# A change to a kernel

A Trainium2 kernel in raw Bass. Each change is traced through the code before it is run; then its result is given, and at the end why.

## The inputs

From the reference program:

~~~python
kernel_name = 'mk_sandwich_d1_jaxref_r4_72d827'
_drawn_inputs = setup_inputs
def setup_inputs(seed: int=0):
    np.random.seed(seed)
    _w = jnp.asarray
    def _L0_attn_setup():
        import jax, jax.numpy as jnp
        import numpy as np
        D_MODEL = 256
        NUM_HEADS = 16
        D_H = D_MODEL // NUM_HEADS
        BATCH, SEQ = (4, 512)
        key = jax.random.key(seed)
        kx, kq, kk, kv, ko = jax.random.split(key, 5)
        sigma = (2.0 / (D_MODEL + D_MODEL)) ** 0.5
        def trunc(k):
            return jax.random.truncated_normal(k, -3.0, 3.0, (D_MODEL, D_MODEL), dtype=jnp.float32) * sigma
        return {'x': jax.random.normal(kx, (BATCH, SEQ, D_MODEL), dtype=jnp.float32), 'Wq': trunc(kq), 'Wk': trunc(kk), 'Wv': trunc(kv), 'Wo': trunc(ko)}
    _L0_attn_in = _L0_attn_setup()
    def _L0_ffn_setup():
        import jax, jax.numpy as jnp
        import numpy as np
        ALPHA = 1.702
        LIMIT = 7.0
        TOP_K = 2
        key = jax.random.key(seed)
        ks = jax.random.split(key, 4)
        B, S, H, E, I = (2, 256, 256, 8, 512)
        return {'hidden_states': jax.random.normal(ks[0], (B, S, H), jnp.float32), 'router_weight': jax.random.normal(ks[1], (E, H), jnp.float32), 'router_bias': jnp.zeros((E,), jnp.float32), 'gate_up_proj': jax.random.normal(ks[2], (E, H, 2 * I), jnp.float32) * 0.02, 'gate_up_bias': jnp.zeros((E, 2 * I), jnp.float32), 'down_proj': jax.random.normal(ks[3], (E, I, H), jnp.float32) * 0.02, 'down_bias': jnp.zeros((E, H), jnp.float32)}
    _L0_ffn_in = _L0_ffn_setup()
    _d = {'L0_attn_x': _L0_attn_in['x'], 'L0_attn_Wq': _L0_attn_in['Wq'], 'L0_attn_Wk': _L0_attn_in['Wk'], 'L0_attn_Wv': _L0_attn_in['Wv'], 'L0_attn_Wo': _L0_attn_in['Wo'], 'L0_ffn_router_weight': _L0_ffn_in['router_weight'], 'L0_ffn_router_bias': _L0_ffn_in['router_bias'], 'L0_ffn_gate_up_proj': _L0_ffn_in['gate_up_proj'], 'L0_ffn_gate_up_bias': _L0_ffn_in['gate_up_bias'], 'L0_ffn_down_proj': _L0_ffn_in['down_proj'], 'L0_ffn_down_bias': _L0_ffn_in['down_bias']}
    _x0 = _d['L0_attn_x']
    _d['L0_attn_x'] = jax.random.normal(jax.random.fold_in(jax.random.key(seed), 1), (8, 1024, 256), dtype=_x0.dtype)
    del _x0
    return _d
def setup_inputs(seed=0):
    import zlib
    import numpy as np
    out = dict(_drawn_inputs(seed))
    spreads = {'L0_ffn_router_bias': (0.0, 0.486),
     'L0_ffn_gate_up_bias': (0.0, 0.1),
     'L0_ffn_down_bias': (0.0, 0.1)}
    factors = {}
    for name, (base, spread) in spreads.items():
        noise = np.random.default_rng([zlib.crc32(name.encode()), seed]).standard_normal(out[name].shape)
        drawn = base * np.exp(spread * noise) if base else spread * noise
        out[name] = jnp.asarray(drawn.astype(out[name].dtype))
    for name, factor in factors.items():
        out[name] = (out[name] * factor).astype(out[name].dtype)
    return out
~~~

## The kernel

This version passes the check below. Parts that the changes do not touch are left out, as marked.

~~~python
from contextlib import ExitStack
import concourse.bass as bass
from concourse import mybir
ALU = mybir.AluOpType
ACT = mybir.ActivationFunctionType
AX = mybir.AxisListType
F32 = mybir.dt.float32
BF16 = mybir.dt.bfloat16
I32 = mybir.dt.int32
U32 = mybir.dt.uint32
P = 128
QUAD = 32
B, S, D = 8, 1024, 256
T = B * S
H, DH = 16, 16
KT = D // P
HALF = 512
NB = HALF // P
SB = S // P
PARTS = 3
E, I = 8, 512
TOPK = 2
KI = I // P
NBIAS = E * 2 * I // P
EPS = 1e-5
SCALE = DH ** -0.5
ALPHA, LIMIT = 1.702, 7.0
# ... lines 28 to 33 stand in the diff
SPARE = 12
ENTRIES = TILES + 4
def opening_stage(nc, const32, const16, c32, c16, gate_up_bias, down_bias, bias_parts, consts_in):
    with ExitStack() as ctx:
# ... lines 38 to 41 left out
        bias_in, rest_ready, part_ready, parts_out = (ctx.enter_context(nc.semaphore(n)) for n in (
            "bias_in", "bias_rest", "bias_part", "bias_parts_out"))
        block = ctx.enter_context(nc.Block())
        @block.sync
        def _(sp):
            sp.dma_start(c32[:], const32).then_inc(consts_in, 16)
            sp.dma_start(c16_in[:], const16).then_inc(consts_in, 16)
            sp.dma_start(b_in[0:NBIAS], gate_up_bias.rearrange("e (a p) -> (e a) p", p=P)).then_inc(bias_in, 16)
            sp.dma_start(b_in[NBIAS:], down_bias.rearrange("e (a p) -> (e a) p", p=P)).then_inc(bias_in, 16)
            sp.wait_ge(part_ready, PARTS)
            sp.dma_start(bias_parts, b_part[:]).then_inc(parts_out, 16)
            sp.wait_ge(parts_out, 16)
        @block.vector
        def _(dve):
            dve.wait_ge(consts_in, 32)
            dve.tensor_copy(c16[:], c16_in[:]).then_inc(consts_in, 1)
            dve.wait_ge(bias_in, 32)
            dve.tensor_copy(b_part[:, 0], b_in[:]).then_inc(part_ready, 1)
            dve.wait_ge(part_ready, 1)
            dve.tensor_tensor(b_rest[:], b_in[:], b_part[:, 0], ALU.subtract).then_inc(rest_ready, 1)
            dve.wait_ge(rest_ready, 1)
            dve.tensor_copy(b_part[:, 1], b_rest[:]).then_inc(part_ready, 1)
            dve.wait_ge(part_ready, 2)
            dve.tensor_tensor(b_part[:, 2], b_rest[:], b_part[:, 1], ALU.subtract).then_inc(part_ready, 1)
            dve.wait_ge(consts_in, 33)
def first_stage(nc, x, wq_t, wk_t, wv_t, qk_parts, v_aug, consts):
# ... lines 68 to 70 left out
    with ExitStack() as ctx:
        def sb(name, shape, dt=F32):
            return ctx.enter_context(nc.sbuf_tensor(name, shape, dt))
        def sem(name):
            return ctx.enter_context(nc.semaphore(name))
        w_qk = sb("w_qk", [P, KT, 2 * D])
        w_v = sb("w_v", [P, KT, D])
        xin = sb("xin", [P, 2, NB, D])
        xn = sb("xn", [P, 2, NB, D])
        stats = sb("a_stats", [P, NB, 6])
        pad = sb("a_pad", [P, 1])
        mv = sb("a_mv", [P, NB, 2])
        var = sb("a_var", [P, NB])
        rstd = sb("a_rstd", [P, NB])
# ... lines 85 to 91 left out
        weights_in = sem("weights_in")
        x_in = [sem(f"x_in{u}") for u in range(2)]
        stats_ready, mv_ready, var_ready, rstd_ready = (sem("a_" + n) for n in ("stats", "mv", "var", "rstd"))
# ... lines 95 to 97 left out
        out_done = [sem(f"a_out{u}") for u in range(2)]
# ... lines 99 to 101 left out
        block = ctx.enter_context(nc.Block())
        @block.sync
        def _(sp):
            for u in range(2):
                sp.dma_start(xin[:, u], x_t[0, u]).then_inc(x_in[u], 16)
            for j, w in enumerate((wq_t, wk_t)):
                sp.dma_start(w_qk[:, :, j * D:(j + 1) * D], w.rearrange("(k p) n -> p k n", p=P)).then_inc(weights_in, 16)
            sp.dma_start(w_v[:], wv_t.rearrange("(k p) n -> p k n", p=P)).then_inc(weights_in, 16)
            def store(b, u):
                sp.wait_ge(part3, b * 8 + 4 * u + 4 + 2)
                for z in range(PARTS):
                    for m in range(4):
                        sp.dma_start(qk_t[b, u, z, m // 2, m % 2], parts[:, u, z, m]).then_inc(out_done[u], 16)
                sp.wait_ge(v_ready, b * 2 + u + 2)
                sp.dma_start(v_t[b, u], vout[:, u].rearrange("p h c d -> p h (c d)")).then_inc(out_done[u], 16)
            with sp.Fori(0, B - 1) as b:
                for u in range(2):
                    sp.wait_ge(xn_ready, b * 2 + u + 1)
                    sp.dma_start(xin[:, u], x_t[b + 1, u]).then_inc(x_in[u], 16)
                    store(b, u)
            for u in range(2):
                store(B - 1, u)
            for u in range(2):
                sp.wait_ge(out_done[u], (B + 1) * STORES * 16)
        @block.vector
        def _(dve):
# ... lines 128 to 159 left out
        def _(act):
# ... lines 161 to 193 left out
        def _(pool):
            def root(n):
                pool.wait_ge(mv_ready, n + 1)
                pool.tensor_tensor(var[:], mv[:, :, 1], consts["eps"], ALU.add).then_inc(var_ready, 1)
                pool.wait_ge(var_ready, n + 1)
                pool.tensor_tensor(rstd[:], var[:], consts["power"], ALU.pow).then_inc(rstd_ready, 1)
            def third(n, u):
                for m in range(4):
                    pool.wait_ge(part2, n * 4 + m + 1)
                    pool.tensor_tensor(parts[:, u, 2, m], rest[:, m % 2], parts[:, u, 1, m],
                                       ALU.subtract).then_inc(part3, 1)
            pool.sem_inc(part3, 2)
            root(0)
            root(1)
            third(0, 0)
            with pool.Fori(0, B - 1) as b:
                for u in range(2):
                    root(b * 2 + 2 + u)
                    third(b * 2 + 1 + u, 1 - u)
            third(STEPS - 1, 1)
        @block.tensor
        def _(pe):
# ... lines 216 to 249 left out
def attention_stage(nc, qk_parts, v_aug, o_t, ident_b, mask_qk, mask_kq, load_expert):
    HEADS, QUADS = B * H, B * H // 4
    SETS, AHEAD = 3, 6
# ... lines 253 to 260 left out
    with ExitStack() as ctx:
        def sb(name, shape, dt=F32):
            return ctx.enter_context(nc.sbuf_tensor(name, shape, dt))
        def sem(name):
            return ctx.enter_context(nc.semaphore(name))
# ... lines 266 to 274 left out
        pad = sb("b_pad", [P, 2])
# ... lines 276 to 279 left out
        rows_in = [sem(f"rows_in{s}") for s in range(SETS * 4)]
        ones, carried = sem("b_ones"), sem("b_carried")
# ... lines 282 to 294 left out
        block = ctx.enter_context(nc.Block())
        @block.sync
        def _(sp):
            def load(n, slot):
                at = 0
                for z, often in ((0, 3), (1, 2), (2, 1)):
                    rows = slice(at, at + often * DH)
# ... lines 302 to 322 left out
        def _(pool):
            def rows(n, slot):
                pool.wait_ge(rows_sb, n + 1)
                pool.wait_ge(carried, n + 1)
                pool.tensor_tensor(pad[:, 1:2], pad[:, 0:1], pad[:, 0:1], ALU.add).then_inc(carried, 1)
                pool.dma_start(qs[ROWS:ROWS_M, slot], mrow[:]).then_inc(rows_in[slot], 16)
            pool.memset(pad[:, 0:1], 0.0).then_inc(carried, 1)
            pool.wait_ge(carried, 1)
            pool.memset(ks[ROWS:ROWS_M], -1.0).then_inc(ones, 1)
            pool.wait_ge(ones, 1)
            def low(n, par):
                pool.wait_ge(s_mhi, n + 1)
                pool.tensor_tensor(mpart[:, 1], rmax[:, par], mpart[:, 0], ALU.subtract).then_inc(s_mlo, 1)
            with pool.Fori(0, LOOP) as i:
                for d in range(SETS * 4):
                    low(i * SETS * 4 + d, d % 2)
                    rows(i * SETS * 4 + d, d)
            for n in range(LOOP * SETS * 4, HEADS):
                low(n, n % 2)
                rows(n, n % (SETS * 4))
        @block.vector
        def _(dve):
# ... lines 345 to 397 left out
        def _(act):
# ... lines 399 to 428 left out
        def _(pe):
# ... lines 430 to 490 left out
            for s in range(4):
                pe.wait_ge(rows_in[s], 16)
# ... lines 493 to 498 left out
class Marks:
    def __init__(self, sem, start):
        self.sem, self.start, self.n = sem, start, 0
    def on(self, instruction):
        instruction.then_inc(self.sem, 1)
        self.n += 1
    def wait(self, engine):
# ... lines 506 to 514 stand in the diff
        def sb(name, shape, dt=F32):
            return ctx.enter_context(nc.sbuf_tensor(name, shape, dt))
        def sem(name):
            return ctx.enter_context(nc.semaphore(name))
# ... lines 519 to 522 left out
        o_in = sb("o_in", [P, 2, KT, HALF])
        rd_in = sb("rd_in", [P, 2, KT, HALF])
        on = sb("on", [P, KT, HALF])
        xin = sb("c_xin", [P, 2, NB, D])
# ... lines 527 to 533 stand in the diff
        var = sb("c_var", [P, 2, NB])
        rstd = sb("c_rstd", [P, 2, NB])
        pad = sb("c_pad", [P, 16])
# ... lines 537 to 540 left out
        ex = sb("ex", [P, NB, E])
        total = sb("total", [P, NB])
        rtotal = sb("rtotal", [P, NB])
        at_f = sb("at_f", [P, NB, TOPK])
        hot = sb("hot", [P, NB, TOPK, E])
        sel = sb("sel", [P, NB + 1, E], BF16)
        pos = sb("pos", [P, NB, E])
# ... lines 548 to 554 stand in the diff
        n_tiles = sb("n_tiles", [P, E])
        upto = sb("upto", [P, E, E])
        ends = sb("ends", [P, E])
        step = sb("step", [P, E])
# ... lines 559 to 568 stand in the diff
        ps_k = ctx.enter_context(nc.psum_tensor("ps_k", [P, HALF], F32))
        weights_in, rd_ready = sem("c_weights_in"), sem("c_rd_ready")
# ... lines 571 to 573 left out
        chain_a, chain_b = sem("chain_a"), sem("chain_b")
        on_ready, w_ps, mv_ready, var_ready, rstd_ready, x1_ready, h_ready, h_free = (sem("c_" + n) for n in (
# ... lines 576 to 581 stand in the diff
        scattered = [sem(f"c_scattered{u}") for u in range(2)]
        o_v = o_t.rearrange("(b t q) (s z d) (u c) -> b u t z q s d c", b=B, t=KT, s=4, z=2, u=2)
        den_v = o_t.rearrange("q (s r) t -> (q s) r t", s=4)[:, DH]
        rd_v = rden.rearrange("(b t h) (u c) -> b u t h c", b=B, t=KT, u=2)
        x_v = x.rearrange("b (u c p) d -> b u p c d", u=2, p=P)
        x1_v = x1.rearrange("(b u c p) d -> b u p c d", b=B, u=2, p=P)
        ps_rv = ps_r[:, 0:NB * E].rearrange("p (c e) -> p c e", e=E)
        ps_kv = ps_k[:, 0:NB * E].rearrange("p (c e) -> p c e", e=E)
        block = ctx.enter_context(nc.Block())
        @block.sync
        def _(sp):
            for k in range(2):
                sp.dma_start(den[:, k * HALF:(k + 1) * HALF], den_v[:, k * HALF:(k + 1) * HALF]).then_inc(den_in[k], 16)
            sp.dma_start(w_o[:], wo_t.rearrange("(k p) n -> p k n", p=P)).then_inc(weights_in, 16)
            sp.dma_start(w_r[:], router_t.rearrange("(k p) n -> p k n", p=P)).then_inc(weights_in, 16)
            sp.dma_start(bias_r[:], router_bias.rearrange("(a e) -> a e", a=1).broadcast_to([P, E])).then_inc(weights_in, 16)
# ... lines 598 to 600 left out
            def load_rden(b, u):
                for t in range(KT):
                    sp.dma_start(rd_in[:, u, t], rd_v[b, u, t].unsqueeze(1).broadcast_to([H // KT, DH, HALF])).then_inc(loads[u], 16)
            def load_x(b, u):
                sp.dma_start(xin[:, u], x_v[b, u]).then_inc(x_loads[u], 16)
# ... lines 606 to 631 left out
            for k in range(SPARE // NB):
                sp.dma_start(xs[DUMMY + k * NB * P:DUMMY + (k + 1) * NB * P, :].rearrange("(c p) d -> p c d", p=P),
                             zeros[:]).then_inc(zeros_out, 16)
            sp.wait_ge(zero_at_ready, 1)
            for u in range(2):
                sp.wait_ge(scattered[u], B * NB * TOPK * 16)
            for e in range(E):
                row = sp.value_load(zero_at[0:1, e:e + 1], min_val=0, max_val=E * REGION - P)
                sp.dma_start(xs[bass.ds(row, P), :], zeros[:, 0]).then_inc(zeros_out, 16)
            for u in range(2):
                sp.wait_ge(stored[u], (B + 1) * 16)
            sp.wait_ge(zeros_out, (E + SPARE // NB) * 16)
        @block.vector
        def _(dve):
# ... lines 646 to 649 left out
            dve.memset(zeros[:], 0.0).then_inc(zeroed, 1)
            for u in range(2):
                dve.sem_inc(stored[u], 16)
            for k in range(2):
                dve.wait_ge(den_in[k], 16)
# ... lines 655 to 660 stand in the diff
            def moments(mark, src, k):
                for c in range(NB):
                    last = dve.bn_stats(stats[:, k, c], src(c))
                mark.on(last)
                mark.wait(dve)
# ... lines 666 to 668 left out
                last.then_inc(mv_ready, 1)
            def choose(n, mark):
                dve.wait_ge(r_ps, n + 1)
                mark.on(dve.tensor_tensor(logits[:], ps_rv, bias_r[:].unsqueeze(1).broadcast_to([P, NB, E]), ALU.add))
                mark.wait(dve)
# ... lines 674 to 677 left out
                mark.wait(dve)
                dve.tensor_tensor(diff[:], top[:], top[:, :, 0:1].broadcast_to([P, NB, E]), ALU.subtract).then_inc(ex_in, 1)
# ... lines 680 to 682 left out
                mark.wait(dve)
                mark.on(dve.tensor_copy(at_f[:], top_at[:, :, 0:TOPK]))
                mark.wait(dve)
# ... lines 686 to 689 left out
                mark.wait(dve)
                dve.tensor_tensor(sel[:, 0:NB], hot[:, :, 0], hot[:, :, 1], ALU.add).then_inc(sel_ready, 1)
            def place(n, u, mark):
                dve.wait_ge(ex_ready, n + 1)
                mark.on(dve.reduce_sum(total[:], ex[:], AX.X))
# ... lines 695 to 702 stand in the diff
                mark.on(dve.tensor_tensor(base, base, ps_k[:, NB * E:(NB + 1) * E], ALU.add))
                for k in range(TOPK):
                    last = dve.tensor_tensor(prod[:, :, k], hot[:, :, k], pos[:], ALU.mult)
                mark.on(last)
# ... lines 707 to 713 stand in the diff
                dve.wait_ge(w_ps, n + 1)
                moments(a, lambda c: ps_w[:, u, c], 0)
                dve.wait_ge(mv_ready, n * 2 + 1)
                dve.tensor_scalar(minus[:], mv[:, 0, :, 0], -1.0, None, ALU.mult).then_inc(minus_ready, 1)
# ... lines 718 to 728 left out
                if before:
                    choose(n - 1, r)
                    place(n - 1, 1 - u, r)
                    assert r.n == CHAIN_B, r.n
# ... lines 733 to 739 stand in the diff
            turn(0, 0, ahead=0, before=False)
            with dve.Fori(0, B - 1) as b:
# ... lines 742 to 747 left out
            dve.wait_ge(chain_b, STEPS * CHAIN_B)
            dve.tensor_copy(zero_at[:], base).then_inc(zero_at_ready, 1)
            mark = Marks(chain_b, STEPS * CHAIN_B)
            mark.on(dve.tensor_tensor(count[:], base, consts["region"], ALU.subtract))
            mark.wait(dve)
            mark.on(dve.tensor_tensor(above[:], count[:].unsqueeze(2).broadcast_to([P, E, T // P]),
                                      consts["tile_at"][:, 0:T // P].unsqueeze(1).broadcast_to([P, E, T // P]), ALU.is_gt))
            mark.wait(dve)
            mark.on(dve.reduce_sum(n_tiles[:], above[:], AX.X))
            mark.wait(dve)
# ... lines 758 to 760 left out
            mark.wait(dve)
            mark.on(dve.reduce_sum(ends[:], upto[:], AX.X))
            mark.wait(dve)
            mark.on(dve.tensor_tensor(past[:], ends[:].unsqueeze(1).broadcast_to([P, ENTRIES, E]),
                                      consts["tile"].unsqueeze(2).broadcast_to([P, ENTRIES, E]), ALU.is_le))
            mark.wait(dve)
            mark.on(dve.tensor_tensor(moved[:], past[:], step[:].unsqueeze(1).broadcast_to([P, ENTRIES, E]), ALU.mult))
            mark.on(dve.reduce_sum(entry[:, 1], past[:], AX.X))
            mark.wait(dve)
# ... lines 770 to 784 stand in the diff
            act.preload_act_table(ACT.Exp)
            def exponentials(n):
                act.wait_ge(ex_in, n + 1)
                act.activation(ex[:], diff[:], ACT.Exp).then_inc(ex_ready, 1)
            def turn(n, u, before=True):
                act.wait_ge(minus_ready, n + 1)
                for c in range(NB):
                    last = act.activation(y[:, c], ps_w[:, u, c], ACT.Identity, bias=minus[:, c:c + 1])
                last.then_inc(centred, 1)
                if before:
                    exponentials(n - 1)
                act.wait_ge(t_ps, n + 1)
                act.activation(h_t[:], ps_t[:], ACT.Copy).then_inc(t_ready, 1)
            turn(0, 0, before=False)
            with act.Fori(0, B - 1) as b:
                turn(b * 2 + 1, 1)
                turn(b * 2 + 2, 0)
            turn(STEPS - 1, 1)
            exponentials(STEPS - 1)
        @block.gpsimd
        def _(pool):
            def root(n, k):
                pool.wait_ge(mv_ready, n * 2 + k + 1)
                pool.tensor_tensor(var[:, k], mv[:, k, :, 1], consts["eps"], ALU.add).then_inc(var_ready, 1)
                pool.wait_ge(var_ready, n * 2 + k + 1)
                pool.tensor_tensor(rstd[:, k], var[:, k], consts["power"], ALU.pow).then_inc(rstd_ready, 1)
# ... lines 811 to 813 left out
                    pool.tensor_tensor(pad[:, 4 + u:5 + u], consts["row"], consts["row"], ALU.add)
# ... lines 815 to 840 left out
        def _(pe):
# ... lines 842 to 874 left out
            with pe.Fori(0, B - 1) as b:
                turn(b * 2 + 1, 1)
# ... lines 877 to 883 stand in the diff
    with ExitStack() as ctx:
        def sb(name, shape, dt=F32):
# ... lines 886 to 892 stand in the diff
        bias_gu = sb("bias_gu", [P, E, 2 * I])
# ... lines 894 to 902 left out
        ps_y = ctx.enter_context(nc.psum_tensor("ps_y", [P, 2, HALF], F32))
        x_in = [sem(f"d_x_in{u}") for u in range(2)]
        xt_ps, xt_ready, gu_ps, gate_ready, sig_ready, up_ready, mid_ready, act_ready, ht_ps, ht_ready, y_ps, y_ready = (
            sem("d_" + n) for n in ("xt_ps", "xt_ready", "gu_ps", "gate_ready", "sig_ready", "up_ready", "mid_ready",
                                    "act_ready", "ht_ps", "ht_ready", "y_ps", "y_ready"))
# ... lines 908 to 914 stand in the diff
                to, of = bias_gu[:, e, half * I:(half + 1) * I], ps_g[:, e % 2, half]
                copy = engine.tensor_copy(to, of) if half else engine.activation(to, of, ACT.Copy)
                copy.then_inc(bias_taken[half], 1)
        block = ctx.enter_context(nc.Block())
        @block.sync
        def _(sp):
            def slots(j):
                return sp.value_load(table[0:1, 0, bass.ds(j, 1)], min_val=0, max_val=DUMMY + (SPARE - 1) * P)
            def load(j, u):
                sp.dma_start(xin[:, u], xs[bass.ds(slots(j), P), :]).then_inc(x_in[u], 16)
# ... lines 925 to 945 stand in the diff
                dve.wait_ge(bias_taken[k], E)
            def gate_of(n, u):
                e = dve.value_load(table[0:1, 1, bass.ds(n, 1)], min_val=0, max_val=E - 1)
                bias = bias_gu[:, bass.ds(e, 1)]
                dve.wait_ge(gu_ps, 2 * n + 1)
                dve.tensor_tensor(raw[:, 0], ps_g[:, u, 0], bias[:, 0, 0:I], ALU.add).then_inc(gate_taken, 1)
# ... lines 952 to 957 stand in the diff
                    n = j + u
                    bias = gate_of(n, u)
                    dve.wait_ge(gu_ps, 2 * n + 2)
                    dve.tensor_tensor(raw[:, 1], ps_g[:, u, 1], bias[:, 0, I:2 * I], ALU.add).then_inc(up_taken, 1)
                    dve.wait_ge(up_taken, n + 2)
                    dve.tensor_scalar(up[:], raw[:, 1], LIMIT, -LIMIT, ALU.min, ALU.max).then_inc(up_ready, 1)
                    dve.wait_ge(up_ready, n + 1)
                    dve.wait_ge(gate_ready, n + 1)
                    dve.scalar_tensor_tensor(mid[:], up[:], 1.0, gate[:, u], ALU.add, ALU.mult).then_inc(mid_ready, 1)
# ... lines 967 to 972 stand in the diff
            act.preload_act_table(ACT.Sigmoid)
            def rows(n, u):
                act.wait_ge(xt_ps, n + 1)
                act.activation(x_t[:, u], ps_x[:], ACT.Copy).then_inc(xt_ready, 1)
            def sigmoid(n, u):
                act.wait_ge(gate_ready, n + 1)
                act.activation(sig[:, u], gate[:, u], ACT.Sigmoid, scale=ALPHA).then_inc(sig_ready, 1)
# ... lines 980 to 983 left out
            with act.Fori(0, TILES // 2) as i:
                j = i * 2
                for u in range(2):
                    n = j + u
                    act.wait_ge(ht_ps, n + 1)
                    act.activation(h_t[:, u], ps_h[:], ACT.Copy).then_inc(ht_ready, 1)
# ... lines 990 to 997 stand in the diff
                return pe.value_load(table[0:1, 1, bass.ds(n, 1)], min_val=0, max_val=E - 1)
            def gate_or_up(n, u, e, half, first=False):
                if not first:
# ... lines 1001 to 1010 left out
            pe.wait_ge(biases_in, 2 * PARTS * 16)
            for k in range(2 * E):
                if k >= 4:
                    pe.wait_ge(bias_taken[k % 2], (k - 4) // 2 + 1)
                pe.matmul(ps_g[:, k // 2 % 2, k % 2], consts["ones_b"][0:3 * QUAD], b_gu[0:3 * QUAD, k // 2, k % 2 * I:(k % 2 + 1) * I],
                          start=True, stop=True).then_inc(bias_ps, 1)
            pe.wait_ge(x_in[0], 16)
            turn_rows(0)
            pe.wait_ge(weights_in, 2 * E * 16)
            for k in range(2):
                pe.wait_ge(bias_taken[k], E)
            e = expert_of(0)
            gate_or_up(0, 0, e, 0, first=True)
            gate_or_up(0, 0, e, 1, first=True)
            pe.wait_ge(x_in[1], 16)
            turn_rows(1)
            with pe.Fori(0, TILES // 2) as i:
                for u in range(2):
                    n = i * 2 + u
                    e = expert_of(n + 1)
                    gate_or_up(n + 1, 1 - u, e, 0)
                    pe.wait_ge(act_ready, n + 1)
                    for k in range(KI):
                        last = pe.transpose(ps_h[:, k * P:(k + 1) * P], act_h[:, u, k * P:(k + 1) * P], consts["ident"])
                    last.then_inc(ht_ps, 1)
                    pe.wait_ge(x_in[u], i * 16 + 32)
                    turn_rows(u)
                    gate_or_up(n + 1, 1 - u, e, 1)
                    e = expert_of(n)
                    pe.wait_ge(ht_ready, n + 1)
                    for k in range(KI):
# ... lines 1042 to 1107 stand in the diff
            with act.Fori(0, 2 * B) as n:
                act.wait_ge(mv_ready, n + 1)
# ... lines 1110 to 1159 stand in the diff
        return nc.dram_tensor(name, shape, dt, kind="Internal").ap()
    qk_parts = scratch("qk_parts", [B * H, 2, PARTS, DH, S], BF16)
    v_aug = scratch("v_aug", [B * H, P, SB, 2 * DH])
# ... lines 1163 to 1178 stand in the diff
        w_dn = sb("w_dn", [P, E, KI, D])
        consts_in, weights_in, biases_in = (ctx.enter_context(nc.semaphore(n)) for n in (
            "consts_in", "expert_weights_in", "expert_biases_in"))
        def load_expert(engine, e):
            for to, of in ((w_gu, gate_up), (w_dn, down)):
                engine.dma_start(to[:, bass.ds(e, 1)], of[bass.ds(e, 1)].rearrange("e (k p) n -> p e k n", p=P)).then_inc(weights_in, 16)
        opening_stage(nc, const32, const16, c32, c16, gate_up_bias, down_bias, bias_parts, consts_in)
        consts, at = {}, 0
# ... lines 1187 to 1189 left out
        for n, name in enumerate(("ident_b", "ones_b", "before_b", "mask_qk", "mask_kq")):
            consts[name] = c16[:, n * P:(n + 1) * P]
        first_stage(nc, x, wq_t, wk_t, wv_t, qk_parts, v_aug, consts)
# ... lines 1193 to 1204 stand in the diff
    wide = {
# ... lines 1206 to 1211 stand in the diff
                                              if wide[n].ndim > 1 else wide[n].astype(np.float32)[None, :], (P, w))
                              for n, w in COLUMNS], axis=1)
    after = index[None, :] > index[:, None]
# ... lines 1215 to 1238 left out
~~~

## The check

Each version is built for the chip and then run in the instruction-level simulator with its race detector on. The run must end, and the outputs must be finite and agree with the reference within bounds. A version can fail by a data race, a semaphore race, a deadlock, NaN or inf, wrong values, a read of memory that it has not written, or a refusal by the build. The simulator fills memory that was never written with NaN and refuses most reads of bytes that still belong to an earlier tile.

## Change 1, to the kernel above

~~~diff
--- before.py
+++ after.py
@@ -28,6 +28,7 @@
 MASKED = -1.0e30
 ROWS = 6 * DH
 ROWS_M = ROWS + 2
+ROW = D + 5
 REGION = T + P
 TILES = T * TOPK // P + E
 DUMMY = E * REGION
@@ -506,9 +507,9 @@
         engine.wait_ge(self.sem, self.start + self.n)
 def output_stage(nc, x, o_t, rden, wo_t, router_t, router_bias, x1, xs, consts, kept, bias_parts, biases, biases_in):
     STEPS = 2 * B
-    CHAIN_A, CHAIN_B = 2, 13
+    CHAIN_A, CHAIN_B = 2, 14
     FIRST = 3
-    slots_all, weights_all, base, table = kept
+    base, table, expert_f = kept
     b_gu, b_dn = biases
     iota_e = consts["iota_e"]
     with ExitStack() as ctx:
@@ -527,7 +528,7 @@
         minus = sb("c_minus", [P, NB])
         y = sb("c_y", [P, NB, D])
         x1_sb = sb("x1_sb", [P, 2, NB, D])
-        h = sb("c_h", [P, 2, NB, D])
+        h = sb("c_h", [P, 2, NB, ROW])
         h_t = sb("h_t", [P, KT, HALF])
         stats = sb("c_stats", [P, 2, NB, 6])
         mv = sb("c_mv", [P, 2, NB, 2])
@@ -548,7 +549,7 @@
         prod = sb("prod", [P, NB, TOPK, E])
         slot_f = sb("slot_f", [P, NB, TOPK])
         slot_i = sb("slot_i", [P, 2, NB * TOPK], I32)
-        zeros = sb("zeros", [P, NB, D])
+        zeros = sb("zeros", [P, NB, ROW])
         zero_at = sb("zero_at", [P, E], I32)
         count = sb("count", [P, E])
         above = sb("above", [P, E, T // P])
@@ -559,10 +560,6 @@
         past = sb("past", [P, ENTRIES, E])
         moved = sb("moved", [P, ENTRIES, E])
         entry = sb("entry", [P, 2, ENTRIES])
-        slots_f = sb("slots_f", [P, T // P * TOPK])
-        at_least = sb("at_least", [P, T // P * TOPK, E - 1])
-        less = sb("less", [P, T // P * TOPK, E - 1])
-        off = sb("off", [P, T // P * TOPK])
         ps_w = ctx.enter_context(nc.psum_tensor("ps_w", [P, 2, NB, D], F32))
         ps_t = ctx.enter_context(nc.psum_tensor("c_ps_t", [P, KT, HALF], F32))
         ps_r = ctx.enter_context(nc.psum_tensor("ps_r", [P, HALF], F32))
@@ -576,6 +573,7 @@
             "on_ready", "w_ps", "mv_ready", "var_ready", "rstd_ready", "x1_ready", "h_ready", "h_free"))
         t_ps, t_ready, r_ps, ex_in, ex_ready, sel_ready, k_ps, slots_ready = (sem("c_" + n) for n in (
             "t_ps", "t_ready", "r_ps", "ex_in", "ex_ready", "sel_ready", "k_ps", "slots_ready"))
+        places_set = sem("c_places_set")
         rows_zero, minus_ready, centred = sem("c_rows_zero"), sem("c_minus_ready"), sem("c_centred")
         base_set, zeroed, zero_at_ready, zeros_out = (sem("c_" + n) for n in ("base_set", "zeroed", "zero_at_ready", "zeros_out"))
         stored = [sem(f"c_stored{u}") for u in range(2)]
@@ -655,6 +653,10 @@
                 dve.reciprocal(den[:, k * HALF:(k + 1) * HALF], den[:, k * HALF:(k + 1) * HALF]).then_inc(rd_ready, 1)
             dve.wait_ge(weights_in, 48)
             dve.wait_ge(base_set, 1)
+            for u in range(2):
+                last = dve.tensor_scalar(h[:, u, :, D + 4], consts["place"], float((u - 2) * TOPK * HALF), None, ALU.add)
+            last.then_inc(places_set, 1)
+            dve.wait_ge(places_set, 1)
             def normalise(n, b, u):
                 dve.wait_ge(loads[u], (b + 1) * 4 * 16)
                 dve.tensor_tensor(on[:], o_in[:, u], rd_in[:, u], ALU.mult).then_inc(on_ready, 1)
@@ -695,8 +697,10 @@
                 mark.wait(dve)
                 mark.on(dve.reciprocal(rtotal[:], total[:]))
                 mark.wait(dve)
-                mark.on(dve.tensor_tensor(weights_all[:, bass.ds(n * NB, NB)], ex[:, :, 0:TOPK],
+                mark.on(dve.tensor_tensor(h[:, u, :, D:D + 2], ex[:, :, 0:TOPK],
                                           rtotal[:].unsqueeze(2).broadcast_to([P, NB, TOPK]), ALU.mult))
+                mark.on(dve.tensor_copy(h[:, u, :, D + 2:D + 4], at_f[:]))
+                mark.on(dve.tensor_scalar(h[:, u, :, D + 4], h[:, u, :, D + 4], float(2 * TOPK * HALF), None, ALU.add))
                 dve.wait_ge(k_ps, n + 1)
                 mark.on(dve.tensor_tensor(pos[:], ps_kv, base.unsqueeze(1).broadcast_to([P, NB, E]), ALU.add))
                 mark.wait(dve)
@@ -707,7 +711,6 @@
                 mark.wait(dve)
                 mark.on(dve.reduce_sum(slot_f[:].rearrange("p c k -> p (c k)"), prod[:].rearrange("p c k e -> p (c k) e"), AX.X))
                 mark.wait(dve)
-                mark.on(dve.tensor_copy(slots_f[:, bass.ds(n * NB * TOPK, NB * TOPK)], slot_f[:].rearrange("p c k -> p (c k)")))
                 dve.tensor_copy(slot_i[:, u], slot_f[:].rearrange("p c k -> p (c k)")).then_inc(slots_ready, 1)
             def turn(n, u, ahead=None, before=True):
                 a, r = Marks(chain_a, n * CHAIN_A), Marks(chain_b, (n - 1) * CHAIN_B)
@@ -733,7 +736,7 @@
                 dve.wait_ge(h_free, n + 1)
                 dve.wait_ge(rstd_ready, n * 2 + 2)
                 for c in range(NB):
-                    last = dve.tensor_scalar(h[:, u, c], x1_sb[:, u, c], mv[:, 1, c, 0:1], rstd[:, 1, c:c + 1], ALU.subtract, ALU.mult)
+                    last = dve.tensor_scalar(h[:, u, c, 0:D], x1_sb[:, u, c], mv[:, 1, c, 0:1], rstd[:, 1, c:c + 1], ALU.subtract, ALU.mult)
                 last.then_inc(h_ready, 1)
                 assert a.n == CHAIN_A, a.n
             normalise(0, 0, 0)
@@ -770,15 +773,7 @@
             mark.on(dve.reduce_sum(entry[:, 0], moved[:], AX.X))
             mark.wait(dve)
             mark.on(dve.tensor_tensor(table[:, 0], entry[:, 0], consts["tile_at"], ALU.add))
-            many = [P, T // P * TOPK, E - 1]
-            mark.on(dve.tensor_tensor(at_least[:], slots_f[:].unsqueeze(2).broadcast_to(many),
-                                      consts["region"][:, 1:E].unsqueeze(1).broadcast_to(many), ALU.is_ge))
-            mark.wait(dve)
-            mark.on(dve.tensor_tensor(less[:], at_least[:], step[:, 0:E - 1].unsqueeze(1).broadcast_to(many), ALU.mult))
-            mark.wait(dve)
-            mark.on(dve.reduce_sum(off[:], less[:], AX.X))
-            mark.wait(dve)
-            mark.on(dve.tensor_tensor(slots_all[:].rearrange("p t k -> p (t k)"), slots_f[:], off[:], ALU.subtract))
+            mark.on(dve.tensor_scalar(expert_f[:], entry[:, 1], float(E - 1), None, ALU.min))
             mark.on(dve.tensor_scalar(table[:, 1], entry[:, 1], float(E - 1), None, ALU.min))
         @block.scalar
         def _(act):
@@ -877,7 +872,7 @@
                 turn(b * 2 + 2, 0)
             turn(STEPS - 1, 1, ahead=False)
             rank(STEPS - 1)
-def expert_stage(nc, xs, ys, weights, biases, loaded, consts, table):
+def expert_stage(nc, xs, ys, weights, biases, loaded, consts, table, expert_f):
     w_gu, w_dn = weights
     b_gu, b_dn = biases
     weights_in, biases_in = loaded
@@ -886,7 +881,13 @@
             return ctx.enter_context(nc.sbuf_tensor(name, shape, dt))
         def sem(name):
             return ctx.enter_context(nc.semaphore(name))
-        xin = sb("d_xin", [P, 2, D])
+        xin = sb("d_xin", [P, 2, ROW])
+        is_it = sb("is_it", [P, 2, TOPK])
+        part_of = sb("part_of", [P, 2, TOPK])
+        weight = sb("weight", [P, TILES + 2])
+        place = sb("place", [P, TILES + 2], I32)
+        place_now = sb("place_now", [P, 2], I32)
+        pad = sb("d_pad", [P, 1])
         x_t = sb("x_t", [P, 2, KT, P])
         gate = sb("gate", [P, 2, I])
         sig = sb("sig", [P, 2, I])
@@ -908,7 +909,8 @@
         gate_taken, up_taken, bias_ps = sem("d_gate_taken"), sem("d_up_taken"), sem("d_bias_ps")
         bias_taken = [sem(f"d_bias_taken{k}") for k in range(2)]
         y_out = [sem(f"d_y_out{u}") for u in range(2)]
-        ys_t = ys.rearrange("(i u p) d -> i u p d", u=2, p=P)
+        is_ready, part_ready, taken, y_free, place_ready, carried = (sem("d_" + n) for n in (
+            "is_ready", "part_ready", "taken", "y_free", "place_ready", "carried"))
         def take_biases(engine, half):
             for e in range(E):
                 engine.wait_ge(bias_ps, 2 * e + half + 1)
@@ -925,21 +927,18 @@
             for u in range(2):
                 load(u, u)
             sp.wait_ge(xt_ps, 1)
+            sp.wait_ge(taken, 2)
             load(2, 0)
             with sp.Fori(0, TILES // 2) as i:
                 j = i * 2
                 for u in range(2):
                     sp.wait_ge(xt_ps, j + u + 2)
+                    sp.wait_ge(taken, 2 * (j + u + 2))
                     load(j + u + 3, 1 - u)
-                    sp.wait_ge(y_ready, j + u + 1)
-                    sp.dma_start(ys_t[i, u], y[:, u]).then_inc(y_out[u], 16)
-            for u in range(2):
-                sp.wait_ge(y_out[u], (TILES // 2 + 1) * 16)
+            for u in range(2):
                 sp.wait_ge(x_in[u], (TILES // 2 + 2 - u) * 16)
         @block.vector
         def _(dve):
-            for u in range(2):
-                dve.sem_inc(y_out[u], 16)
             dve.sem_inc(up_taken, 1)
             take_biases(dve, 1)
             for k in range(2):
@@ -952,6 +951,16 @@
                 dve.wait_ge(gate_taken, n + 1)
                 dve.tensor_scalar(gate[:, u], raw[:, 0], LIMIT, None, ALU.min).then_inc(gate_ready, 1)
                 return bias
+            def destine(n, i, u):
+                dve.wait_ge(x_in[u], i * 16 + 16)
+                dve.tensor_scalar(is_it[:, u], xin[:, u, D + 2:D + 4], expert_f[:, bass.ds(n, 1)], None, ALU.is_equal).then_inc(is_ready, 1)
+                dve.wait_ge(is_ready, n + 1)
+                dve.tensor_tensor(part_of[:, u], is_it[:, u], xin[:, u, D:D + 2], ALU.mult).then_inc(part_ready, 1)
+                dve.tensor_tensor(place[:, bass.ds(n, 1)], xin[:, u, D + 4:D + 5], is_it[:, u, 1:2], ALU.add).then_inc(taken, 1)
+                dve.wait_ge(part_ready, n + 1)
+                dve.reduce_sum(weight[:, bass.ds(n, 1)], part_of[:, u], AX.X).then_inc(taken, 1)
+            for u in range(2):
+                destine(u, 0, u)
             with dve.Fori(0, TILES // 2) as i:
                 j = i * 2
                 for u in range(2):
@@ -967,6 +976,7 @@
                     dve.wait_ge(mid_ready, n + 1)
                     dve.wait_ge(sig_ready, n + 1)
                     dve.tensor_tensor(act_h[:, u], mid[:], sig[:, u], ALU.mult).then_inc(act_ready, 1)
+                    destine(n + 2, i + 1, u)
             gate_of(TILES, 0)
         @block.scalar
         def _(act):
@@ -990,8 +1000,30 @@
                     rows(n + 2, u)
                     sigmoid(n + 1, 1 - u)
                     act.wait_ge(y_ps, n + 1)
-                    act.wait_ge(y_out[u], i * 16 + 16)
-                    act.activation(y[:, u], ps_y[:, u, 0:D], ACT.Copy).then_inc(y_ready, 1)
+                    act.wait_ge(taken, 2 * (n + 1))
+                    act.wait_ge(y_free, n + 1)
+                    act.activation(y[:, u], ps_y[:, u, 0:D], ACT.Copy, scale=weight[:, bass.ds(n, 1)]).then_inc(y_ready, 1)
+        @block.gpsimd
+        def _(pool):
+            def send(n, u):
+                pool.wait_ge(y_ready, n + 1)
+                pool.tensor_tensor(place_now[:, u:u + 1], place[:, bass.ds(n, 1)], consts["zero"].bitcast(I32), ALU.add).then_inc(place_ready, 1)
+                pool.wait_ge(place_ready, n + 1)
+                pool.wait_ge(carried, n + 1)
+                pool.tensor_tensor(pad[:], consts["zero"], consts["zero"], ALU.add).then_inc(carried, 1)
+                pool.indirect_dma_start(out=ys, out_offset=bass.IndirectOffsetOnAxis(place_now[:, u:u + 1], 0),
+                                        in_=y[:, u], in_offset=None).then_inc(y_out[u], 16)
+            pool.sem_inc(y_free, 2)
+            pool.sem_inc(carried, 1)
+            for u in range(2):
+                send(u, u)
+            with pool.Fori(1, TILES // 2) as i:
+                for u in range(2):
+                    pool.wait_ge(y_out[u], i * 16)
+                    pool.sem_inc(y_free, 1)
+                    send(i * 2 + u, u)
+            for u in range(2):
+                pool.wait_ge(y_out[u], TILES // 2 * 16)
         @block.tensor
         def _(pe):
             def expert_of(n):
@@ -1042,66 +1074,65 @@
                         pe.matmul(ps_y[:, u, 0:D], h_t[:, u, k * P:(k + 1) * P], w_dn[:, bass.ds(e, 1), k], start=(k == 0), stop=False)
                     pe.matmul(ps_y[:, u, 0:D], consts["ones_b"][0:3 * QUAD], b_dn[0:3 * QUAD, bass.ds(e, 1)],
                               start=False, stop=True).then_inc(y_ps, 1)
-def combine_stage(nc, ys, x1, out, consts, slots_all, weights_all):
+def combine_stage(nc, ys, x1, out):
     with ExitStack() as ctx:
         def sb(name, shape, dt=F32):
             return ctx.enter_context(nc.sbuf_tensor(name, shape, dt))
         def sem(name):
             return ctx.enter_context(nc.semaphore(name))
-        CHAIN = 5
-        rows = sb("rows", [P, 2, NB * TOPK, D])
-        slot_i = sb("e_slot_i", [P, 2, NB * TOPK], I32)
+        CHAIN = 2
+        rows = sb("rows", [P, 2, NB, TOPK, D])
         x1_in = sb("x1_in", [P, 2, NB, D])
-        first = sb("first", [P, NB, D])
         both = sb("both", [P, NB, D])
-        normed = sb("normed", [P, NB, D])
+        normed = sb("normed", [P, 2, NB, D])
         res = sb("res", [P, 2, NB, D])
         stats = sb("e_stats", [P, NB, 6])
         mv = sb("e_mv", [P, NB, 2])
         std = sb("e_std", [P, NB])
         rstd = sb("e_rstd", [P, NB])
-        pad = sb("e_pad", [P, 4])
-        slots_now = [sem(f"e_slots{u}") for u in range(2)]
-        carried = [sem(f"e_carried{u}") for u in range(2)]
-        gathered = [sem(f"gathered{u}") for u in range(2)]
+        pad = sb("e_pad", [P, 1])
+        rows_in = [sem(f"e_rows_in{u}") for u in range(2)]
         x1_loaded = [sem(f"x1_loaded{u}") for u in range(2)]
-        chain, mv_ready, std_ready, res_ready = (sem("e_" + n) for n in ("chain", "mv_ready", "std_ready", "res_ready"))
+        chain, both_ready, mv_ready, std_ready, normed_ready, added = (sem("e_" + n) for n in (
+            "chain", "both_ready", "mv_ready", "std_ready", "normed_ready", "added"))
         out_done = [sem(f"e_out{u}") for u in range(2)]
+        ys_v = ys[TOPK:].rearrange("(b u c p k) d -> b u p c (k d)", b=B, u=2, p=P, k=TOPK)
         x1_v = x1.rearrange("(b u c p) d -> b u p c d", b=B, u=2, p=P)
         out_v = out.rearrange("b (u c p) d -> b u p c d", u=2, p=P)
         block = ctx.enter_context(nc.Block())
         @block.sync
         def _(sp):
-            for u in range(2):
-                sp.dma_start(x1_in[:, u], x1_v[0, u]).then_inc(x1_loaded[u], 16)
+            def load_rows(b, u):
+                sp.dma_start(rows[:, u].rearrange("p c k d -> p c (k d)"), ys_v[b, u]).then_inc(rows_in[u], 16)
+            def load_x1(b, u):
+                sp.dma_start(x1_in[:, u], x1_v[b, u]).then_inc(x1_loaded[u], 16)
             def store(b, u):
-                sp.wait_ge(res_ready, b * 2 + u + 1)
+                sp.wait_ge(added, b * 2 + u + 3)
                 sp.dma_start(out_v[b, u], res[:, u]).then_inc(out_done[u], 16)
+            for u in range(2):
+                load_rows(0, u)
+                load_x1(0, u)
             with sp.Fori(0, B - 1) as b:
                 for u in range(2):
+                    sp.wait_ge(both_ready, b * 2 + u + 1)
+                    load_rows(b + 1, u)
                     store(b, u)
-                    sp.dma_start(x1_in[:, u], x1_v[b + 1, u]).then_inc(x1_loaded[u], 16)
+                    load_x1(b + 1, u)
             for u in range(2):
                 store(B - 1, u)
             for u in range(2):
                 sp.wait_ge(out_done[u], (B + 1) * 16)
         @block.gpsimd
         def _(pool):
-            def gather(n, u):
-                for k in range(NB * TOPK):
-                    pool.indirect_dma_start(out=rows[:, u, k], out_offset=None, in_=ys,
-                                            in_offset=bass.IndirectOffsetOnAxis(slot_i[:, u, k:k + 1], 0)).then_inc(gathered[u], 16)
-            for u in range(2):
-                pool.sem_inc(carried[u], 1)
-                pool.wait_ge(slots_now[u], 1)
-                gather(u, u)
-            with pool.Fori(0, B - 1) as b:
-                for u in range(2):
-                    n = b * 2 + u
-                    pool.wait_ge(slots_now[u], b + 2)
-                    pool.wait_ge(carried[u], b + 1)
-                    pool.tensor_tensor(pad[:, 2 * u:2 * u + 1], consts["row"], consts["row"], ALU.add).then_inc(carried[u], 1)
-                    gather(n + 2, u)
+            pool.sem_inc(added, 2)
+            for u in range(2):
+                pool.sem_inc(out_done[u], 16)
+            with pool.Fori(0, B) as b:
+                for u in range(2):
+                    pool.wait_ge(normed_ready, b * 2 + u + 1)
+                    pool.wait_ge(x1_loaded[u], (b + 1) * 16)
+                    pool.wait_ge(out_done[u], (b + 1) * 16)
+                    pool.tensor_tensor(res[:, u], normed[:, u], x1_in[:, u], ALU.add).then_inc(added, 1)
         @block.scalar
         def _(act):
             act.preload_act_table(ACT.Sqrt)
@@ -1110,50 +1141,29 @@
                 act.activation(std[:], mv[:, :, 1], ACT.Sqrt, bias=EPS).then_inc(std_ready, 1)
         @block.vector
         def _(dve):
-            for u in range(2):
-                dve.sem_inc(out_done[u], 16)
-            def slots(n, u):
-                dve.tensor_copy(slot_i[:, u], slots_all[:, bass.ds(n * NB, NB)].rearrange("p c k -> p (c k)")).then_inc(slots_now[u], 1)
-            def step(n, b, u, more=True):
-                mark = Marks(chain, n * CHAIN)
-                dve.wait_ge(gathered[u], (b + 1) * NB * TOPK * 16)
-                for c in range(NB):
-                    last = dve.tensor_scalar(first[:, c], rows[:, u, 2 * c], weights_all[:, bass.ds(n * NB + c, 1), 0], None, ALU.mult)
-                mark.on(last)
-                mark.wait(dve)
-                for c in range(NB):
-                    last = dve.scalar_tensor_tensor(both[:, c], rows[:, u, 2 * c + 1], weights_all[:, bass.ds(n * NB + c, 1), 1],
-                                                    first[:, c], ALU.mult, ALU.add)
-                mark.on(last)
-                mark.wait(dve)
-                if more:
-                    slots(n + 2, u)
-                for c in range(NB):
-                    last = dve.bn_stats(stats[:, c], both[:, c])
-                mark.on(last)
-                mark.wait(dve)
-                dve.memset(pad[:, 2 * u + 1:2 * u + 2], 0.0)
-                for c in range(NB):
-                    last = dve.bn_aggr(mv[:, c], stats[:, c])
-                last.then_inc(mv_ready, 1)
-                dve.wait_ge(std_ready, n + 1)
-                mark.on(dve.reciprocal(rstd[:], std[:]))
-                mark.wait(dve)
-                for c in range(NB):
-                    last = dve.tensor_scalar(normed[:, c], both[:, c], mv[:, c, 0:1], rstd[:, c:c + 1], ALU.subtract, ALU.mult)
-                mark.on(last)
-                mark.wait(dve)
-                dve.wait_ge(x1_loaded[u], (b + 1) * 16)
-                dve.wait_ge(out_done[u], (b + 1) * 16)
-                dve.tensor_tensor(res[:, u], normed[:], x1_in[:, u], ALU.add).then_inc(res_ready, 1)
-                assert mark.n == CHAIN, mark.n
-            for u in range(2):
-                slots(u, u)
-            with dve.Fori(0, B - 1) as b:
-                for u in range(2):
-                    step(b * 2 + u, b, u)
-            for u in range(2):
-                step(2 * (B - 1) + u, B - 1, u, more=False)
+            with dve.Fori(0, B) as b:
+                for u in range(2):
+                    n = b * 2 + u
+                    mark = Marks(chain, n * CHAIN)
+                    dve.wait_ge(rows_in[u], (b + 1) * 16)
+                    dve.tensor_tensor(both[:], rows[:, u, :, 0], rows[:, u, :, 1], ALU.add).then_inc(both_ready, 1)
+                    dve.wait_ge(both_ready, n + 1)
+                    for c in range(NB):
+                        last = dve.bn_stats(stats[:, c], both[:, c])
+                    mark.on(last)
+                    mark.wait(dve)
+                    dve.memset(pad[:], 0.0)
+                    for c in range(NB):
+                        last = dve.bn_aggr(mv[:, c], stats[:, c])
+                    last.then_inc(mv_ready, 1)
+                    dve.wait_ge(std_ready, n + 1)
+                    mark.on(dve.reciprocal(rstd[:], std[:]))
+                    mark.wait(dve)
+                    dve.wait_ge(added, n + 1)
+                    for c in range(NB):
+                        last = dve.tensor_scalar(normed[:, u, c], both[:, c], mv[:, c, 0:1], rstd[:, c:c + 1], ALU.subtract, ALU.mult)
+                    last.then_inc(normed_ready, 1)
+                    assert mark.n == CHAIN, mark.n
 def ffn_attention_kernel(nc, x, wq_t, wk_t, wv_t, wo_t, router_t, router_bias, gate_up, gate_up_bias, down, down_bias,
                          const32, const16, out):
     def scratch(name, shape, dt=F32):
@@ -1163,16 +1173,15 @@
     o_t = scratch("o_t", [B * H // 4, P, S])
     rden = scratch("rden", [B * H, S])
     x1 = scratch("x1", [T, D])
-    xs = scratch("xs", [DUMMY + SPARE * P, D])
-    ys = scratch("ys", [TILES * P, D])
+    xs = scratch("xs", [DUMMY + SPARE * P, ROW])
+    ys = scratch("ys", [TOPK * (T + 1), D])
     bias_parts = scratch("bias_parts", [E * (2 * I + D) // P, PARTS, P], BF16)
     with ExitStack() as ctx:
         def sb(name, shape, dt=F32):
             return ctx.enter_context(nc.sbuf_tensor(name, shape, dt))
         c32 = sb("c32", list(const32.shape))
         c16 = sb("c16", list(const16.shape), BF16)
-        slots_all = sb("slots_all", [P, T // P, TOPK], I32)
-        weights_all = sb("weights_all", [P, T // P, TOPK])
+        expert_f = sb("expert_f", [P, ENTRIES])
         base = sb("base", [P, E])
         table = sb("table", [P, 2, ENTRIES], I32)
         w_gu = sb("w_gu", [P, E, KT, 2 * I])
@@ -1193,12 +1202,12 @@
         attention_stage(nc, qk_parts, v_aug, o_t, consts["ident_b"], consts["mask_qk"], consts["mask_kq"], load_expert)
         b_gu = sb("b_gu", [P, E, 2 * I], BF16)
         b_dn = sb("b_dn", [P, E, D], BF16)
-        output_stage(nc, x, o_t, rden, wo_t, router_t, router_bias, x1, xs, consts, (slots_all, weights_all, base[:], table),
+        output_stage(nc, x, o_t, rden, wo_t, router_t, router_bias, x1, xs, consts, (base[:], table, expert_f),
                      bias_parts, (b_gu, b_dn), biases_in)
-        expert_stage(nc, xs, ys, (w_gu, w_dn), (b_gu, b_dn), (weights_in, biases_in), consts, table)
-        combine_stage(nc, ys, x1, out, consts, slots_all, weights_all)
+        expert_stage(nc, xs, ys, (w_gu, w_dn), (b_gu, b_dn), (weights_in, biases_in), consts, table, expert_f)
+        combine_stage(nc, ys, x1, out)
 COLUMNS = (("ident", P), ("iota_e", E), ("row", 1), ("region", E), ("tile_at", ENTRIES), ("tile", ENTRIES),
-           ("not_after", E * E), ("eps", NB), ("power", NB))
+           ("not_after", E * E), ("eps", NB), ("power", NB), ("place", NB), ("zero", 1))
 def constants():
     import numpy as np
     index = np.arange(P)
@@ -1206,6 +1215,7 @@
         "ident": np.eye(P), "iota_e": np.arange(E), "row": index.reshape(P, 1), "region": np.arange(E) * REGION,
         "tile_at": np.arange(ENTRIES) * P, "tile": np.arange(ENTRIES),
         "not_after": (np.arange(E)[None, :] <= np.arange(E)[:, None]).reshape(-1),
+        "place": TOPK * (index[:, None] + P * np.arange(NB)[None, :] + 1), "zero": np.zeros(1),
         "eps": np.full(NB, EPS), "power": np.full(NB, -0.5),
     }
     const32 = np.concatenate([np.broadcast_to(wide[n].astype(np.float32).reshape(-1 if wide[n].ndim == 1 else P, w)
~~~

### Trace

1. Hunks in order.
 - `ROW = D + 5` = 261. `CHAIN_B` goes 13→14. `kept` becomes `base, table, expert_f`.
 - `h` and `zeros` widen to ROW. `slots_f`, `at_least`, `less`, `off` go. `places_set` is new, with two setup writes to `h[:, u, :, D + 4]`.
 - `place` writes weights, expert ids and destination into `h` columns 256..260. The `slots_f` copy goes, and `h` is normalised into `0:D`.
 - The tail of the vector stream writes `expert_f` instead of `slots_all`.
 - Expert stage: `xin` widens; new `is_it, part_of, weight, place, place_now, pad`; six new semaphores; `destine` on vector; scaled evacuation on scalar; a new pool stream scatters `y` to `ys`; the sync stores go.
 - Combine stage: gathers become plain loads, the residual add moves to pool, and `normed` is doubled.
 - `xs` is ROW wide, `ys` has TOPK*(T+1) = 16386 rows, and constants `place` and `zero` are added.

2. Chain count. `place` loses one `mark.on` and gains two: 13 - 1 + 2 = 14, so the assert holds. The final `slot_i` copy follows a `mark.wait` that counts every mark, the three row-column writes included. `slots_ready` therefore also announces columns 256..260 of `h`.

3. Could `place(n, u)` overwrite `h[:, u]` while scatter n-2 still reads it? `turn(n)` ran `dve.wait_ge(h_free, n + 1)` before it wrote columns 0:D of that half, and `place(n)` comes one turn later. For turns 0 and 1 the setup write precedes everything. The pool lines that raise `h_free` and the scatter operand `h[:, u, c]` are left out; nothing printed contradicts a full-row operand.

4. Destination numbers. Setup for u=0 is place-2048 and for u=1 place-1024. Each `place` adds 2*2*512 = 2048. Step 0 gives place, step 1 place+1024, step 2 place+2048, step 15 place+15360. With place = 2*(p+128c+1), this is 2*(token+1). The largest is 2*8192 = 16384, plus 1 for the second choice is 16385, inside 16386 rows. fp32 holds it exactly. The read-modify-write of column 260 has its previous writer waited through the chain, and the first is closed by `places_set`.

5. Padding rows. Each expert's rows are followed by 128 zero rows, and the dummy tiles by `zeros` too, all 261 columns wide. A zero row has ids (0,0), weight 0 and destination 0. In an expert 0 tile `is_it` is (1,1), place is 0+1 = 1, weight 0. In other tiles place is 0. Rows 0 and 1 are skipped by `ys[TOPK:]`. Real rows match exactly one choice, so every row 2..16385 is written once.

6. Do the padding rows race? Sends n and n+1 are not ordered: before `send(2i)` only `y_out[0]` ≥ i*16 is required, which covers tile 2i-2 and not 2i-1. Adjacent dummy tiles both write `ys` row 0. The Trainium skill (DMA: Bandwidth & Descriptors) warns that of duplicate scatter indices one write lands. Here all candidate values are zero times a finite `y`, and nothing reads row 0 or 1, so values are unharmed. The overlap is nevertheless an unordered write pair in DRAM. How the detector takes the footprint of indirect writes on one queue is not shown. This stays open as a small risk.

7. `destine` and the loads. Preload tile 0 and 1; `load(2, 0)` waits `xt_ps` 1 and `taken` 2, both of tile 0. In the loop, j+u = 0 waits `taken` 4 (tile 1) before loading tile 3 into half 1. Last, j+u = 135 waits `taken` 274 (tile 136) and loads tile 138. `destine(n + 2, i + 1, u)` waits x_in[u] ≥ (i+2)*16, the load of tile 2i+2+u; next load of that half needs `taken`, so two transfers never fill one count. The last is tile 137, needing x_in[1] = 69*16; odd tiles 1..137 are 69 loads. `weight` and `place` have 138 columns, `expert_f` 140.

8. Same-engine reads. `is_it` → `is_ready` n+1 → `part_of` and `place`. `part_of` → `part_ready` n+1 → `reduce_sum`. The second `taken` of tile n comes after vector's three `xin` readers, because the wait on `part_ready` covers `is_it` and `part_of` and the count 2(n+1) needs the `place` increment too. All closed.

9. Cycle check. `destine(n+2)` on vector follows `act_ready` n+1. It needs the load that waits for `xt_ps` n+1 and `taken` 2(n+1). Tile n was taken two tile steps earlier and tile n's transposes precede its matmuls. PE's `turn_rows` for n+2 waits the same load. Startup: vector's bias work needs PE's bias matmuls, issued before `x_in[0]`, and scalar's bias copies, which need the same matmuls. No cycle.

10. Scalar to pool. `y_free` begins at 2; tile 2 needs 3, raised after `y_out[0]` ≥ 16 in trip i=1; tile 2i+u needs 2i+u+1 and that trip raises it to exactly that. Tile 135 needs 136: 2 + 67*2 = 136. `y_ready` n+1 follows `taken` 2(n+1), so pool's read of `place` is covered. `place_now[:, u]` is rewritten only after `y_out[u]` i*16, and the DMA waits `place_ready`. `carried` starts at 1 and orders the pad writes. The final wait, 68*16, matches 68 sends per half. The removed sync waits on `y_out` go with the removed presets.

11. Operand legality. `place` is fp32 written to int32 on vector. Pool adds three int32 operands, all SBUF, exact according to the Trainium skill (GPSIMD Engine Reference). Scalar Copy takes a per-partition `scale`; the Trainium skill (ScalarE: Activation LUTs) allows scale as a `[128,1]` pointer. A register-indexed one is the less tried form, but vector already used such pointer scalars. Constant `place` is (128, 4) and `zero` has one column, both fitting the printed concatenation.

12. Space. The output stage shrinks. The expert stage grows by about 1.2 KiB, and resident weights, biases and work tiles come to roughly 185 KiB, well below 208. No tight sum.

13. Combine stage. `ys[2:]` has 16384 = 8*2*4*128*2 rows, grouped token by token. `rows` half u is reloaded after `both_ready` n+1. `mv` → scalar → `std_ready`. `normed[:, u]` waits `added` n+1, with preset 2 meaning residual n-2 is done. Pool waits `normed_ready`, `x1_loaded` and `out_done` (b+1)*16, with preset 16. The store waits `added` n+3, its own add; `load_x1(b+1)` follows that same wait. Two marks match CHAIN = 2. The last `out_done` is (8+1)*16. The previous stage ended with pool waiting for both `y_out` counts, so `ys` has landed.

14. Weighing. No certain fault was found. The riskiest access is the scatter to `ys`: its real rows are distinct and closed by `y_out` before combine. What remains is the unordered, value-free overlap at rows 0 and 1, then the register-indexed scale operand. The forecast is a pass, with a data race as the main alternative.

Verdict before the run: it passes the check (chance of passing: 73 in 100).

### Result

The version failed with a data race.

~~~text
RaceCondition: Single-core race (core 0)
WRITE(ys) without proper synchronization with prior op WRITE(ys) that updates d_y_out0 to 1072, but this WRITE only waited on d_y_out0 >= 1056. Both are SDMA packets (numbered per (queue, engine) ring, over the whole run, in the order their producers registered them): prior is packets on SWDGE queue 0 (qPoolDynamic) engines 0,1,2,3,4,5,6,7,8,9,10,11,12,13,14,15 (#388 on engine 0); current is packets on SWDGE queue 0 (qPoolDynamic) engines 0,1,2,3,4,5,6,7,8,9,10,11,12,13,14,15 (#389 on engine 0): the two DMAs spray these bytes over their engines differently (or the simulator does not know which [cut]
Prior Instruction I-8685 :  PL DMACopy out=[dt.float32@ys_set:[[256, 16386], [1, 256]]] in=[dt.float32@d_y_set:[[512, 128], [1, 256]], dt.int32@place_now_set:[[2, 128], [1, 1]], R[Pool_last_index_8683]] queue=qPoolDynamic mode=Copy oob_is_err=True cce_op=AluOpType.bypass single_packet=False ant_dge_precooked=False  update:S[d_y_out0]+=16
Current Instruction I-8701 :  PL DMACopy out=[dt.float32@ys_set:[[256, 16386], [1, 256]]] in=[dt.float32@d_y_set+256:[[512, 128], [1, 256]], dt.int32@place_now_set+1:[[2, 128], [1, 1]], R[Pool_last_index_8699]] queue=qPoolDynamic mode=Copy oob_is_err=True cce_op=AluOpType.bypass single_packet=False ant_dge_precooked=False  update:S[d_y_out1]+=16
~~~

## Trying a fix

Step 6 found this. Tile 132's scatter raises `d_y_out0` to 67*16 = 1072; tile 133's waited for 66*16 = 1056. Both write padding row 0 or 1. Each send must wait for the other half's preceding send: equal values do not order writes. The message is cut.

~~~diff
--- before.py
+++ after.py
@@ -1017,4 +1017,6 @@
             pool.sem_inc(carried, 1)
             for u in range(2):
+                if u:
+                    pool.wait_ge(y_out[0], 16)
                 send(u, u)
             with pool.Fori(1, TILES // 2) as i:
@@ -1022,4 +1024,5 @@
                     pool.wait_ge(y_out[u], i * 16)
                     pool.sem_inc(y_free, 1)
+                    pool.wait_ge(y_out[1 - u], (i + u) * 16)
                     send(i * 2 + u, u)
             for u in range(2):
~~~

Tile 2i now waits for `y_out[1]` at i*16, and tile 2i+1 for `y_out[0]` at (i+1)*16, so every scatter follows its predecessor's full count. Each awaited DMA is already issued, so no cycle arises, and no increment or tile is added. The combine stage comes after the failing point and may hide a second fault, such as `both` being rewritten on vector without a wait on `normed_ready`. A pass is likelier. Chance of passing: 78 in 100.

The patched version failed with a data race.

~~~text
RaceCondition: Single-core race (core 0)
WRITE(both) without proper synchronization with prior op READ(both) which is DVE instruction #4416, but this WRITE is only synchronized with DVE instructions through #4415.
Prior Instruction I-9183 : DVE TensorScalarPtr wait:S[e_added]>=R[DVE_tmp_9160] out=[dt.float32@normed_set:[[2048, 128], [1, 256]]] in=[dt.float32@both_set:[[1024, 128], [1, 256]], dt.float32@e_mv_set:[[8, 128], [1, 1]], dt.float32@e_rstd_set:[[4, 128], [1, 1]]] op0=AluOpType.subtract reverse0=False op1=AluOpType.mult reverse1=False apply_transpose=False is_tensor_scalar_addr=False is_scalar_tensor_tensor=False is_tensor_tensor_scan=False negate_second_output=False 
[cut]
~~~

### A second try, on top of the first

The run shows the first fault gone: the scatters no longer race, and a second fault that it hid, named in the first try's forecast, now shows in `combine_stage`. The prior READ, DVE #4416, is the `tensor_scalar` into `normed` that waits for `added`; it reads `both`. The next step's `tensor_tensor(both[:], ...)` waits only for `rows_in[u]`. Vector's last wait on its own work in step n is the `mark.wait` after `reciprocal`, so its knowledge ends at #4415. The message is cut after the prior instruction. Change 1 moved the residual add to pool and dropped vector's wait after `normed`. A repair can make vector wait for `normed_ready` n+1 before `both` is rewritten; at the step's end that wait also covers the reads of `mv` and `rstd`.

~~~diff
--- before.py
+++ after.py
@@ -1167,4 +1167,5 @@
                         last = dve.tensor_scalar(normed[:, u, c], both[:, c], mv[:, c, 0:1], rstd[:, c:c + 1], ALU.subtract, ALU.mult)
                     last.then_inc(normed_ready, 1)
+                    dve.wait_ge(normed_ready, n + 1)
                     assert mark.n == CHAIN, mark.n
 def ffn_attention_kernel(nc, x, wq_t, wk_t, wv_t, wo_t, router_t, router_bias, gate_up, gate_up_bias, down, down_bias,
~~~

The last of the four `normed` instructions raises `normed_ready` to n+1, so the wait covers all four readers of `both`, `mv` and `rstd` before step n+1 rewrites them. It depends on vector's own issued work, so it adds no cycle, and `CHAIN` stays 2. `stats` is covered through `std_ready`, `normed` through `added`, `rows` through `both_ready`. What remains is an unseen fault in pool's add or the stores; a pass is likely. Chance of passing: 87 in 100.

The patched version passed the check.

The run confirms that both races are gone under the check; it was not run on a chip. The patch cures them but gives up two scatters in flight. The first cause says "padding row 0 or 1": two scatters can share only row 0. It says each send "must wait": separate sink rows per parity would also do. Repeats of row 0 inside one scatter remain, and no wait can order those.

## Why change 1 failed

The Trainium skill (DMA: Bandwidth & Descriptors) gives the rule: one queue does not order a write after an earlier write; a wait for the earlier one's full completion count does. Before the change, sync stored each tile to its own block `ys_t[i, u]`, so neighbours never overlapped.

The second message gives the other rule: vector's program order alone does not close a read before its own later write; a semaphore count raised by the read itself or by a later vector compute instruction must be waited for, or an explicit drain must stand between. The old `mark.wait(dve)` after `normed` did that.

On a chip the scatter overlap is likely harmless: both writers carry weight 0 times a finite `y`, and `ys_v = ys[TOPK:]` never reads row 0. There only the checker objects.

The trace in hindsight. Step 6 found the place, then weighed the pair by value: "values are unharmed", a "small risk". The check fails on a data race whatever the values are. Step 6 left open how the detector takes indirect rows, and the forecast of a pass leaned on that gap.

Counting would have made the overlap certain. The padding rows in the last tiles of the eight experts sum to a multiple of 128 below 8*128, so at most 128 + 7 = 135 tiles hold real rows and tile 135 is always dummy. With exactly 135, every expert has a remainder, so tile 134 is padded and also writes row 0. With fewer, tiles 134 and 135 are both dummy. Step 14 named an overlap at rows 0 and 1, but no two scatters share row 1: only the padded last tile of expert 0 writes it.

Step 13 did not visit the rewrite of `both` after the previous step's `normed` instructions read it.

To carry over. When two DMAs can write the same bytes, as when padding rows of two scatters share a sink row, check that the later one is issued only once its engine knows the earlier one complete, for instance after a wait for the earlier one's full completion count. Two semaphores by parity, where each send waits only for its own half's, leave neighbours unordered, and equal or unread values do not excuse the pair under a race detector. When an instruction moves to another engine, check what the wait in front of it also protected.
